# A change to a kernel

A Trainium2 kernel in raw Bass. Each change is traced through the code before it is run; then its result is given, and at the end why.

## The inputs

From the reference program:

~~~python
kernel_name = 'mk_sandwich_d1_jaxref_r8_b0f2b5'
~~~

The reference program's inputs, by name, type and shape:

~~~text
L0_attn_x: float32 [8, 256, 256]
L0_attn_Wq: float32 [256, 256]
L0_attn_Wk: float32 [256, 64]
L0_attn_Wv: float32 [256, 64]
L0_attn_Wo: float32 [256, 256]
L0_attn_b_out: float32 [256]
L0_ffn_w_router: float32 [8, 256]
L0_ffn_wg: float32 [8, 640, 256]
L0_ffn_wu: float32 [8, 640, 256]
L0_ffn_wd: float32 [8, 256, 640]
L0_ffn_sg: float32 [2, 640, 256]
L0_ffn_su: float32 [2, 640, 256]
L0_ffn_sd: float32 [2, 256, 640]
~~~

## The kernel

This version passes the check below. Parts that the changes do not touch are left out, as marked.

~~~python
from contextlib import ExitStack
import concourse.bass as bass
from concourse import mybir
F32 = mybir.dt.float32
F32R = mybir.dt.float32r
BF16 = mybir.dt.bfloat16
U32 = mybir.dt.uint32
ALU = mybir.AluOpType
ACT = mybir.ActivationFunctionType
AXX = mybir.AxisListType.X
P = 128
NB = 8
NT = 16
# ... lines 14 to 27 left out
LAST = len(CHUNKS)
# ... lines 29 to 34 left out
START = -18
LAG = 16
EARLY = 55
JOIN = 64
# ... lines 39 to 60 stand in the diff
    return [c[0] for c in CHUNKS].index(q)
def narrow(c):
    return DENSE <= c < LAST and UNITS[sequence(c) - 1][1] == 1
def wide_of(c):
# ... lines 65 to 69 left out
def splits():
    at, first = [0], {}
# ... lines 72 to 76 left out
    for q in range(1, NK + 2):
        for m in range(IC):
            use = first.get((q, m), LAST + m)
            w = max([n for n in range(min(use, LAST)) if at[n] <= at[min(use, LAST)] - AHEAD] + [DENSE - 2])
# ... lines 81 to 83 left out
            out.setdefault(c, []).append((q, m))
    return out
def plan():
    out = []
# ... lines 88 to 94 stand in the diff
                for what, at in stages.items():
# ... lines 96 to 101 stand in the diff
        for o in ORDER.split():
            if o == "2" and 0 <= n < 64:
                out.append(("pass2", n))
            if o == "x" and 0 <= n < 64:
                out.append(("exp", n))
            if o == "a":
                out.extend(("early", k) for k in firsts)
            if o == "d":
                out.extend(("tops", k) for k in firsts)
            if o == "b":
                out.extend(("late", k) for k in firsts)
            if o == "l":
                out.extend(("lates", k) for k in firsts)
            if o == "w" and 0 <= n - 2 < 64:
                out.append(("weigh", n - 2))
            if o == "W" and 0 <= n - 2 < 64 and n % 2:
# ... lines 118 to 129 stand in the diff
                        out.append(("neg", k // 4, 0))
                        halves.append([k // 4, 1])
            if o in ("m1", "m2", "m3"):
                for h in halves[:1]:
                    if h[1] == int(o[1]):
                        out.append(("neg", h[0], h[1]))
# ... lines 136 to 154 left out
    for c in range(NC + 4):
# ... lines 156 to 191 left out
        if c < NC + 1:
# ... lines 193 to 195 left out
            out.extend(("o_stats", i) for i in done)
        elif c == NC + 1:
            for t in range(4):
                out.append(("last", LAST4 + t))
            out.extend(("finish", LAST4 + t) for t in range(4))
    return out
def banks(stages):
    use, after, lates, pair, count, ring, crossed = {}, {}, {}, {}, [0] * 8, [3, 4, 5, 6], 0
# ... lines 204 to 210 stand in the diff
            for m in range(n):
                ring.remove(b + m)
                ring.append(b + m)
            if n == 2:
# ... lines 215 to 229 left out
        elif s[0] in ("rank", "token", "xt", "cross"):
# ... lines 231 to 239 left out
class Waits:
    def __init__(self, eng):
        self.eng, self.known = eng, {}
    def wait_ge(self, sem, value):
        if value > self.known.get(sem, 0):
            self.eng.wait_ge(sem, value)
            self.known[sem] = value
def build(nc, x, xt, wqkv, wo, bout, wr, wsh, wa, wb, wc, rope, cf32, cbf, crf, out):
    ctx = ExitStack()
    with ctx:
        def sem(name):
            return ctx.enter_context(nc.semaphore(name))
        def sb(name, shape, dt, stack=ctx):
            return stack.enter_context(nc.sbuf_tensor(name, shape, dt))
        PS = ctx.enter_context(nc.psum_tensor("PS", [P, 4096], F32))
        def bank(b, lo=0, hi=512):
            return PS[:, 512 * b + lo:512 * b + hi]
# ... lines 257 to 268 left out
        CF = sb("CF", [P, 512], F32)
        identf = CF[:, 0:128]
# ... lines 271 to 277 left out
        CR = sb("CR", [P, 256], BF16)
        ES = sb("ES", [P, NT, NE], F32)
        CMB = sb("CMB", [P, NT, NE], F32)
# ... lines 281 to 288 stand in the diff
        BB = sb("BB", [1, 3, 256], BF16, behind)
        BR = sb("BR", [1, 2, 256], F32, behind)
        B3 = sb("B3", [P, 256], BF16, behind)
        ones3 = sb("ones3", [P, 128], BF16, behind)
        EW = sb("EW", [P, NT, 2 * NE], F32, behind)
        behind.close()
# ... lines 295 to 297 left out
        def ab(name, shape, dt):
            return sb(name, shape, dt, att)
        QC = ab("QC", [P, 2, 32, 64], BF16)
        KC = ab("KC", [P, 2, NG, 2, 64], BF16)
        WQ = ab("WQ", [P, 2, 384], F32)
        ROPE = ab("ROPE", [P, 2, 16], F32)
        mean = ab("mean", [P, P], F32)
        RQ = ab("RQ", [P, 2, 384], F32)
        RA = ab("RA", [P, 2, 320], F32)
        RB = ab("RB", [P, 2, 320], F32)
        RR = ab("RR", [P, 2, 320], F32)
# ... lines 309 to 317 stand in the diff
        NBF = ab("NBF", [P, 2, 48], BF16)
        PF = ab("PF", [P, 3, 1536], F32)
        CB = ab("CB", [P, 166], BF16)
# ... lines 321 to 330 left out
        early = ExitStack()
# ... lines 332 to 336 left out
        late = ExitStack()
# ... lines 338 to 342 left out
        SG = sb("SG", [P, 3, 128], F32)
# ... lines 344 to 364 left out
        WIDX = sb("WIDX", [P, NK], U32)
        XG = sb("XG", [P, 2, 2, 256], F32)
        XGH = sb("XGH", [P, 2, 512], F32R)
# ... lines 368 to 379 stand in the diff
        d_sh = [sem(f"d_sh{k}") for k in range(3)]
        d_xn, d_xg, d_ys = ([sem(f"{n}{k}") for k in range(2)] for n in ("d_xn", "d_xg", "d_ys"))
        d_yg = [sem(f"d_yg{i}") for i in range(NT)]
        picked = [sem(f"picked{k}") for k in range(2)]
        dn4, l_acc = sem("dn4"), sem("l_acc")
# ... lines 385 to 391 stand in the diff
        o_st, o_mv, o_ve, o_rs, o_n, o_y = (sem(n) for n in ("o_st", "o_mv", "o_ve", "o_rs", "o_n", "o_y"))
        r_a, r_r = sem("r_a"), sem("r_r")
        q_1, q_2, q_3, q_4 = (sem(f"q_{k}") for k in range(1, 5))
        k_1, k_2, k_3, k_4, k_5 = (sem(f"k_{k}") for k in range(1, 6))
        v_1 = sem("v_1")
        n_0, n_1, n_2, n_3 = (sem(f"n_{k}") for k in range(4))
        right0, top0, laid, n_m, scored, expd, pv, sums, zeroed, ev = (sem(n) for n in ("right0", "top0", "laid", "n_m", "scored", "expd", "pv", "sums", "zeroed", "ev"))
        wrs, w_hi, w_lo, h_hi, h_lo, dn, rt, x_hi, ymix = (
            sem(n) for n in ("wrs", "w_hi", "w_lo", "h_hi", "h_lo", "dn", "rt", "x_hi", "ymix"))
        silu, rs_, w_idx, lay = sem("silu"), sem("slots"), sem("w_idx"), sem("lay")
        stages = plan()
        use, after, lates = banks(stages)
# ... lines 404 to 410 stand in the diff
                    KC[:, T, :, :, :].rearrange("p h u (s d) -> p h u s d", d=8))
        def dense(c):
            return not DENSE <= c < LAST
        def both(c, src):
            n = wide_of(c)
            if narrow(c):
                o = src[:, 0:2 * n].rearrange("p (i m f) -> p i m f", m=2, f=128)
# ... lines 418 to 423 left out
        def mixed(e, c):
            if 0 <= c:
                b, k = use["up", c, 1] if dense(c) else use["up", c]
                e.wait_ge(free[b], k)
# ... lines 428 to 435 left out
        def read(e, key):
            if key in use:
                b, k = use[key]
                e.wait_ge(free[b], k)
        def made(e, key):
            if key in use:
                b, k = use[key]
                e.wait_ge(full[b], k)
        block = ctx.enter_context(nc.Block())
        @block.tensor
        def _(eng):
            e = Waits(eng)
            def mm(o, l, r, start, stop=True):
                return eng.matmul(o, l, r, start=start, stop=stop, skip_group_check=True)
            def take(key):
                b, k = use[key]
                e.wait_ge(free[b], k - 1)
                e.wait_ge(n_m, after.get(key, 0))
                return b
            def half_turn(key, src, idn):
                c = take(key)
                for k in range(2):
                    t = eng.transpose(bank(c, 128 * k, 128 * k + 128), src[:, 128 * k:128 * k + 128], idn)
                t.then_inc(full[c], 1)
# ... lines 460 to 464 left out
            def tops(k, c, a):
                for j in range(2):
                    at = 256 * j + 128 * a
                    t = mm(bank(c, at, at + 128), heads(k, a, 0, 128)[:, j, :], side(k, a, 0, 128), False)
                return t
            def turned(n):
# ... lines 471 to 477 left out
            def early(k):
# ... lines 479 to 485 left out
            def pass2(n):
                for a in range(2):
                    e.wait_ge(d_nm[a], 16 * (n // 4 + 1))
# ... lines 489 to 493 left out
                mm(v[:, 0, :, :], side(n, 0, 128, 256), heads(n, 0, 128, 256), True).then_inc(right0, 1)
# ... lines 495 to 497 left out
                mm(o[0], side(n, 0, 0, 128), heads(n, 0, 0, 256), True).then_inc(scored, 1)
                e.wait_ge(right0, n + 1)
                mm(v[:, 1, :, :], side(n, 1, 128, 256), heads(n, 1, 128, 256), False).then_inc(scored, 1)
# ... lines 501 to 503 left out
            def late(k):
                c, f0, f1, m = lates[k]
                cs = (c, c + 1)
                e.wait_ge(free[c], f0)
                e.wait_ge(free[c + 1], f1)
# ... lines 509 to 516 left out
            def weigh(n):
# ... lines 518 to 521 left out
                if m == 0:
                    e.wait_ge(ev, h)
                for kb in range(2):
                    for r in range(4):
                        j, a = r // 2, r % 2
# ... lines 527 to 533 stand in the diff
                q, ic, n = CHUNKS[c]
                hi, lo = WH[q % 2], WL[q % 2]
                if c < 2:
                    e.wait_ge(expd, 64)
                e.wait_ge(w_lo, IC * q + ic + n)
                if dense(c):
# ... lines 540 to 542 left out
                    for m in range(2):
                        o = bank(take(("up", c, m)))
                        k6 = 0
                        for k in range(2):
                            at = 768 * ic + 256 * k + 128 * m
# ... lines 548 to 552 left out
                        t.then_inc(full[use["up", c, m][0]], 1)
# ... lines 554 to 567 left out
                else:
                    for m in range(2):
                        o = bank(b, 256 * m, 256 * m + 256)
                        k6 = 0
                        for k in range(2):
                            at = 768 * ic + 256 * k + 128 * m
# ... lines 574 to 585 left out
            def down(c):
# ... lines 587 to 591 left out
                for k in range(parts):
                    b = 4 + k // 2 if dense(c) else 4 + q % 2
                    lies = 0 if narrow(c) else k % 2
                    at = 768 * (ic + k) + 512 if narrow(c) else 768 * ic + 512
# ... lines 596 to 623 left out
            def turn_block(k):
# ... lines 625 to 627 left out
                for q in range(n):
                    for h in range(2):
                        at = 128 * n * h + 128 * q
                        t = eng.transpose(bank(c, at, at + 128), XG[:, k % 2, q, 128 * h:128 * h + 128], identf)
                t.then_inc(full[c], 1)
            for s in stages:
                what, i = s[0], s[1]
                if what == "mean":
                    e.wait_ge(zero, 1)
                    e.wait_ge(d_wq, 16)
                    c = take(s)
                    for k in range(2):
                        t = mm(bank(c, 0, 384), mean[:, :], WQ[:, k, :], k == 0, k == 1)
                    t.then_inc(full[c], 1)
# ... lines 642 to 648 stand in the diff
                    t.then_inc(full[c], 1)
                elif what == "early":
                    early(i)
                elif what == "late":
                    late(i)
                elif what == "turn":
# ... lines 655 to 657 left out
                    for T in range(2):
                        t = eng.transpose(o[0:48, 128 * T:128 * T + 128], NBF[:, T, :], ident)
                    t.then_inc(full[c], 1)
                elif what == "pass2":
# ... lines 662 to 684 stand in the diff
                    half_turn(s, YY[:, i % 2, :], identf)
                elif what == "b_route":
                    read(e, ("b_turn2", i))
                    e.wait_ge(wrs, 2)
                    c = take(s)
                    for k in range(2):
                        for a in (XH, XL):
                            t = mm(bank(c, 0, 16), a[:, k, 128 * i:128 * i + 128], WRX[:, k, :, :].rearrange("p a e -> p (a e)"),
# ... lines 693 to 700 left out
                elif what == "ring" and s[1][0] == 6:
                    e.wait_ge(ev, 32)
# ... lines 703 to 709 left out
        def _(eng):
            e = Waits(eng)
            eng.dma_start(WQ[:, :, :], wqkv.rearrange("(k p) n -> p k n", p=P)).then_inc(d_wq, 16)
            eng.dma_start(CF[:, :], cf32).then_inc(d_cf, 16)
            def copy(o, i):
                return eng.activation(o, i, ACT.Copy)
# ... lines 716 to 722 stand in the diff
                    made(e, ("f_qkv", i))
                    e.wait_ge(f_rs, i + 1)
                    e.wait_ge(r_a, i - 1)
                    e.wait_ge(v_1, i - 1)
                    eng.activation(RQ[:, i % 2, :], bank(c, 0, 384), ACT.Copy, scale=RS[:, i:i + 1]).then_inc(free[c], 1)
                elif what == "k_first":
                    T, r, vb, v, R, Rt, Q, K = parts_of(i)
                    e.wait_ge(r_r, i + 1)
                    e.wait_ge(zero, 5)
                    e.wait_ge(d_k[T], 16 * (i // 2))
                    copy(K[:, :, 0, 1:6:2, :], R[:, 32:40, :].unsqueeze(2).broadcast_to([P, 8, 3, 8])).then_inc(k_1, 1)
                elif what == "k_third":
                    T, r, vb, v, R, Rt, Q, K = parts_of(i)
                    e.wait_ge(k_2, i + 1)
                    copy(K[:, :, 0, 2:5:2, :], Rt[:, 32:40, :].unsqueeze(2).broadcast_to([P, 8, 2, 8])).then_inc(k_3, 1)
                elif what == "k_twice":
                    T = i % 2
                    e.wait_ge(k_5, i + 1)
                    copy(KC[:, T, :, 1, 0:48], KC[:, T, :, 0, 0:48]).then_inc(k_4, 1)
                elif what == "turned":
                    made(e, ("turn", i))
                    for a in range(2):
                        e.wait_ge(d_nm[a], 16 * (i - 1))
                    copy(NMT[:, i % 2, :], bank(c, 0, 128).bitcast(BF16)[0:48, :]).then_inc(free[c], 1)
                elif what == "exp":
                    e.wait_ge(scored, 2 * i + 2)
                    e.wait_ge(pv, i - 2)
                    eng.activation(PF[:, i % 3, :], PS[:, 0:1536], ACT.Exp, scale=SCALE).then_inc(expd, 1)
# ... lines 751 to 762 stand in the diff
                    e.wait_ge(d_xn[i % 2], 16 * (i // 2))
                    copy(YY[:, i % 2, :], bank(c, 0, 256)).then_inc(b_y, 1)
                    eng.activation(bank(c, 0, 256), bank(c, 0, 256), ACT.Square, accum_out=BN[:, 16 + i, 0:1]).then_inc(free[c], 1)
                elif what == "b_norm2":
                    e.wait_ge(c_nb, i + 1)
                    eng.activation(YY[:, i % 2, :], X1[:, i, :], ACT.Identity, bias=BN[:, 16 + i, 1:2], scale=RS[:, 32 + i:33 + i]).then_inc(c_x2, 1)
                elif what == "b_high":
# ... lines 770 to 772 left out
                elif what == "b_kept":
                    made(e, ("b_route", i))
                    copy(EW[:, i, :], bank(c, 0, 16)).then_inc(free[c], 1)
                elif what == "split":
# ... lines 777 to 788 left out
                    copy(WH[q % 2][:, 768 * m:768 * m + 768], RAW[raw_of(q)][:, 768 * m:768 * m + 768]).then_inc(w_hi, 1)
                elif what == "up":
# ... lines 791 to 795 left out
                    eng.activation(ss, both(i, bank(b))[0], ACT.Silu).then_inc(free[b] if dense(i) else silu, 1)
                elif what == "hh":
                    n = wide_of(i)
                    e.wait_ge(dn, i - 3)
                    if narrow(i):
                        made(e, ("cross", i))
                        copy(HH[:, i % 4, 0:n], bank(use["cross", i][0], 0, n)).then_inc(h_hi, 1)
                    else:
                        mixed(e, i)
                        copy(HH[:, i % 4, 0:n], HF[:, i % 2, 0:n]).then_inc(h_hi, 1)
                elif what == "xt":
# ... lines 807 to 810 left out
                    copy(XGH[:, i % 2, 0:n], bank(c, 0, n)).then_inc(x_hi, 1)
                elif what == "down" and not dense(i) and ends(i):
# ... lines 813 to 818 left out
                    copy(YO[:, q % 2, 0:n, :].rearrange("p q d -> p (q d)"), bank(b, 0, 256 * n)).then_inc(free[b], 1)
# ... lines 820 to 825 left out
        def _(eng):
# ... lines 827 to 829 left out
            def rope_part(i):
                T, r, vb, v, R, Rt, Q, K = parts_of(i)
# ... lines 832 to 839 left out
                eng.tensor_tensor(rb[:, :, 1, :], qk[:, :, 0, :], S[:, :, 1, :], ALU.mult).then_inc(r_a, 1)
            def first(i):
                T, r, vb, v, R, Rt, Q, K = parts_of(i)
# ... lines 843 to 845 left out
                e.wait_ge(zero, 5)
                e.wait_ge(d_q[T], 16 * (i // 2))
                eng.tensor_copy(Q[:, :, 0:3, :], R[:, 0:32, :].unsqueeze(2).broadcast_to([P, 32, 3, 8])).then_inc(q_1, 1)
            def second(i):
                T, r, vb, v, R, Rt, Q, K = parts_of(i)
# ... lines 851 to 853 left out
                eng.tensor_tensor(Rt[:, 32:40, :], R[:, 32:40, :], K[:, :, 0, 1, :], ALU.subtract).then_inc(k_2, 1)
            def third(i):
                T, r, vb, v, R, Rt, Q, K = parts_of(i)
                e.wait_ge(q_2, i + 1)
                eng.tensor_copy(Q[:, :, 3:5, :], Rt[:, 0:32, :].unsqueeze(2).broadcast_to([P, 32, 2, 8])).then_inc(q_3, 1)
                e.wait_ge(q_3, i + 1)
                eng.tensor_tensor(Q[:, :, 5, :], Rt[:, 0:32, :], Q[:, :, 3, :], ALU.subtract).then_inc(q_4, 1)
            def fourth(i):
                T, r, vb, v, R, Rt, Q, K = parts_of(i)
                e.wait_ge(k_3, i + 1)
                eng.tensor_tensor(K[:, :, 0, 0, :], Rt[:, 32:40, :], K[:, :, 0, 2, :], ALU.subtract).then_inc(k_5, 1)
            def maxima(k, part):
# ... lines 866 to 868 left out
                if part == 0:
                    c = use["early", k][0]
                    made(e, ("early", k))
                    eng.tensor_reduce(o, bank(c).rearrange("p (h t) -> p h t", t=128), AXX, ALU.max, negate=True).then_inc(free[c], 1)
                else:
                    c = lates[k][0]
# ... lines 875 to 891 stand in the diff
                    src = BO if k == 2 else WO[:, k, :]
                    eng.bn_stats(BN[:, 48 + k, :], src[:, :]).then_inc(wo_s, 1)
                    e.wait_ge(wo_s, 2 * k + 1)
                    eng.bn_aggr(MV[:, 48 + k, :], BN[:, 48 + k, :]).then_inc(wo_s, 1)
                    e.wait_ge(wo_s, 2 * k + 2)
                    eng.tensor_scalar(src[:, :], src[:, :], MV[:, 48 + k, 0:1], None, ALU.subtract, ALU.bypass).then_inc(wo_c, 1)
# ... lines 898 to 913 left out
            def pick(part, k):
# ... lines 915 to 917 left out
                sg, s1, s2 = SG[:, 0, w], SG[:, 1, w], SG[:, 2, w]
# ... lines 919 to 947 left out
            def places():
# ... lines 949 to 951 left out
                eng.scalar_tensor_tensor(out=CUM[:, :, :], in0=BASE[:, :, :], scalar=1.0 / 256, in1=NBK[:, :, :], op0=ALU.mult, op1=ALU.add).then_inc(lay, 1)
                eng.tensor_scalar(BACK1[:, 0, :], NBK[:, 0, :], 256.0, None, ALU.mult, ALU.bypass)
                eng.tensor_scalar(BACK1[:, 1, :], BASE[:, 1, :], 0.5, None, ALU.mult, ALU.bypass).then_inc(lay, 1)
                eng.tensor_tensor(SL[:, :, :], rank, BASE[:, 0, :].unsqueeze(1).broadcast_to([P, NT, NE]), ALU.add)
                e.wait_ge(lay, 3)
                eng.tensor_scalar(FST[:, 0:1], CUM[:, 0, 7:8], 2.0, float(SUB - NE), ALU.mult, ALU.max).then_inc(lay, 1)
                eng.tensor_tensor(EQ[:, :, :], rank, BACK1[:, 0, :].unsqueeze(1).broadcast_to([P, NT, NE]), ALU.is_ge).then_inc(free[c], 1)
                eng.scalar_tensor_tensor(out=BACK1[:, 2, :], in0=CUM[:, 0, :], scalar=-256.0, in1=BACK1[:, 1, :], op0=ALU.mult, op1=ALU.add).then_inc(lay, 1)
                e.wait_ge(lay, 4)
                eng.tensor_scalar(FST[:, 1:2], FST[:, 0:1], 128.0, None, ALU.mult, ALU.bypass).then_inc(lay, 1)
# ... lines 962 to 971 left out
            def choose(k):
# ... lines 973 to 1030 left out
                elif k == 13:
                    eng.tensor_tensor(GE[:, :, :, :], units.rearrange("p (w k) -> p w k", w=2).unsqueeze(3).broadcast_to([P, 2, NK, NE]),
                                      CUM[:, :, :].unsqueeze(2).broadcast_to([P, 2, NK, NE]), ALU.is_ge)
                    eng.tensor_tensor(EQ[:, :, :], EQ[:, :, :], CMB[:, :, :], ALU.mult).then_inc(rt, 1)
# ... lines 1035 to 1037 left out
                    eng.scalar_tensor_tensor(out=EB[:, 0, :], in0=EB[:, 0, :], scalar=NE - 0.5, in1=EB[:, 0, :], op0=ALU.is_lt, op1=ALU.mult).then_inc(rs_, 1)
# ... lines 1039 to 1041 left out
                    eng.tensor_scalar(EB[:, 0, :], EB[:, 0, :], float(NE - 1), float(P), ALU.min, ALU.mult).then_inc(rs_, 1)
# ... lines 1043 to 1046 left out
                elif k == 20:
                    c = use["token", 0][0]
                    made(e, ("token", 0))
                    eng.tensor_copy(IDS[:, :], bank(c, 0, 2 * SUB)).then_inc(free[c], 1)
                    e.wait_ge(free[c], use["token", 0][1])
# ... lines 1052 to 1059 left out
            def up(c):
# ... lines 1061 to 1072 left out
                eng.tensor_tensor(hf, ss, both(c, bank(b))[1], ALU.mult).then_inc(free[b], 1)
            def combine(c):
                tg = (c if c < DENSE else c - LAST) // IC
                e.wait_ge(dn, c + 1)
                for q in range(4):
# ... lines 1078 to 1085 left out
                    if q % 2:
                        t.then_inc(free[b], 1)
            def mix(i):
                tg, q = i // 4, i % 4
                b, k = use["down", IC * tg, 4 + q // 2]
                e.wait_ge(free[b], k)
                e.wait_ge(rt, 23)
                e.wait_ge(d_yg[i], 32)
                for k in range(2):
                    e.wait_ge(ymix, 2 * i + k)
                    eng.scalar_tensor_tensor(out=ACC[:, i, :], in0=YG[:, i % (NT - 1), k, :], scalar=WAB[:, k, i:i + 1], in1=ACC[:, i, :],
                                             op0=ALU.mult, op1=ALU.add).then_inc(ymix, 1)
            for s in stages:
                what, i = s[0], s[1]
                if what == "mean":
                    c = use[s][0]
                    made(e, s)
# ... lines 1103 to 1109 stand in the diff
                    eng.bn_aggr(MV[:, i, :], BN[:, i, :]).then_inc(f_mv, 1)
                elif what == "f_rope":
                    rope_part(i)
                elif what == "f_first":
                    first(i)
                elif what == "f_second":
                    second(i)
                elif what == "f_third":
                    third(i)
                elif what == "f_fourth":
                    fourth(i)
                elif what == "tops":
# ... lines 1122 to 1129 stand in the diff
                    eng.scalar_tensor_tensor(out=X1[:, i, :], in0=YY[:, i % 2, :], scalar=RS[:, 16 + i:17 + i], in1=X1[:, i, :],
                                             op0=ALU.mult, op1=ALU.add).then_inc(b_x1, 1)
                elif what == "b_stats2":
                    e.wait_ge(b_x1, i + 1)
                    eng.bn_stats(BN[:, 32 + i, :], X1[:, i, :]).then_inc(c_st, 1)
                elif what == "b_dev2":
                    e.wait_ge(c_st, i + 1)
                    eng.bn_aggr(MV[:, 32 + i, :], BN[:, 32 + i, :]).then_inc(c_mv, 1)
                elif what == "b_low":
                    c, k = use["b_turn2", i]
                    e.wait_ge(c_xh, i + 1)
                    eng.tensor_tensor(XL[:, :, 128 * i:128 * i + 128], bank(c, 0, 256).rearrange("p (k t) -> p k t", k=2),
                                      XH[:, :, 128 * i:128 * i + 128].bitcast(F32), ALU.subtract).then_inc(free[c], 1)
# ... lines 1143 to 1155 left out
                elif what == "hl":
                    n = wide_of(i)
                    e.wait_ge(h_hi, i + 1)
                    if narrow(i):
                        c = use["cross", i][0]
                        eng.tensor_tensor(HL[:, i % 4, 0:n], bank(c, 0, n), HH[:, i % 4, 0:n].bitcast(F32), ALU.subtract).then_inc(free[c], 1)
                    else:
                        eng.tensor_tensor(HL[:, i % 4, 0:n], HF[:, i % 2, 0:n], HH[:, i % 4, 0:n].bitcast(F32), ALU.subtract).then_inc(h_lo, 1)
                elif what == "xt":
# ... lines 1165 to 1167 left out
                    eng.tensor_tensor(XGL[:, i % 2, 0:n], bank(c, 0, n), XGH[:, i % 2, 0:n].bitcast(F32), ALU.subtract).then_inc(free[c], 1)
# ... lines 1169 to 1173 left out
                elif what == "o_stats":
                    q = i % 4
                    b, k = use["down", LAST + IC * (i // 4), 4 + q // 2]
                    e.wait_ge(free[b], k)
# ... lines 1178 to 1200 left out
        def _(eng):
            e = Waits(eng)
            eng.memset(mean[:, :], 1.0 / 256).then_inc(zero, 1)
            eng.memset(mhalf[:, :], -0.5)
            eng.memset(QC[:, :, :, 48:64], 0.0).then_inc(zero, 1)
            eng.memset(KC[:, :, :, :, 48:64], 0.0).then_inc(zero, 1)
            e.wait_ge(zero, 3)
            eng.memset(KC[:, :, :, :, 48:51], 1.0)
            e.wait_ge(d_cb, 16)
            for T in range(2):
                own = slice(51 + 3 * T, 54 + 3 * T)
                eng.tensor_copy(QC[:, T, :, own], CB[:, 160:163].unsqueeze(1).broadcast_to([P, 32, 3]))
                t = eng.tensor_copy(KC[:, T, :, :, own], CB[:, 163:166].unsqueeze(1).unsqueeze(2).broadcast_to([P, NG, 2, 3]))
# ... lines 1214 to 1220 stand in the diff
            e.wait_ge(zero, 8)
            eng.memset(ones3[0:3, :], 1.0).then_inc(zero, 1)
            e.wait_ge(zero, 9)
            def deviation(i, ve, rs, k):
# ... lines 1225 to 1227 left out
            def neg(m, part):
                src = NM[:, m % 2, :, :].rearrange("p t (i a) -> p t a i", a=2)
                nb = NBF[:, :, :].rearrange("p t (a s i) -> p t a s i", a=2, s=3)
                nr = NR[:, :, :].rearrange("p t (a i) -> p t a i", a=2)
                if part == 0:
# ... lines 1233 to 1236 left out
                    eng.tensor_copy(nb[:, :, :, 0, :], src).then_inc(n_0, 1)
                elif part == 1:
                    e.wait_ge(n_0, m + 1)
                    eng.tensor_tensor(nr, src, nb[:, :, :, 0, :], ALU.subtract).then_inc(n_1, 1)
# ... lines 1241 to 1280 left out
            for s in stages:
# ... lines 1282 to 1289 left out
                elif what == "f_rope":
                    T, r, vb, v, R, Rt, Q, K = parts_of(i)
# ... lines 1292 to 1294 left out
                elif what == "b_dev":
                    read(e, ("b_out", i))
                    eng.tensor_scalar(VE[:, 16 + i:17 + i], BN[:, 16 + i, 0:1], 1.0 / 256, EPS, ALU.mult, ALU.add).then_inc(b_ve, 1)
                    e.wait_ge(b_ve, i + 1)
                    eng.tensor_tensor(RS[:, 16 + i:17 + i], VE[:, 16 + i:17 + i], mhalf[:, :], ALU.pow).then_inc(b_rs, 1)
                elif what == "b_dev2":
# ... lines 1301 to 1303 left out
                    eng.tensor_scalar(BN[:, 16 + i, 1:2], MV[:, 32 + i, 0:1], RS[:, 32 + i:33 + i], -1.0, ALU.mult, ALU.mult).then_inc(c_nb, 1)
# ... lines 1305 to 1326 left out
                    eng.tensor_tensor(X1[:, i, :], X1[:, i, :], ACC[:, i, :], ALU.add).then_inc(o_y, 1)
        @block.sync
        def _(eng):
# ... lines 1330 to 1339 stand in the diff
            eng.dma_start(CB[:, :].bitcast(mybir.dt.uint16), cbf).then_inc(d_cb, 16)
            load_xt(1)
            load_x(1)
            def constants():
                eng.dma_start(WO[:, :, :], wo.rearrange("(k p) n -> p k n", p=P)).then_inc(d_wo, 16)
# ... lines 1345 to 1352 left out
            for s in stages:
# ... lines 1354 to 1360 left out
                elif what == "k":
# ... lines 1362 to 1366 left out
                    if T and b < NB - 2:
                        load_xt(b + 2)
                        load_x(b + 2)
                    if i == 1:
# ... lines 1371 to 1376 stand in the diff
                    for a in range(2):
                        eng.dma_start(QT[64 * a + 48:64 * a + 51, b % 3, 8 * h:8 * h + 8, :],
                                      NMT[24 * a:24 * a + 24, i % 2, :]).then_inc(d_nm[a], 16)
                elif what == "prepare" and i == 4:
                    e.wait_ge(wo_c, 7)
                    e.wait_ge(zero, 8)
# ... lines 1383 to 1387 left out
                elif what == "down" and not dense(i) and ends(i):
# ... lines 1389 to 1391 left out
                    e.wait_ge(free[b], k)
# ... lines 1393 to 1424 left out
def kernel(L0_attn_x, L0_attn_Wq, L0_attn_Wk, L0_attn_Wv, L0_attn_Wo, L0_attn_b_out, L0_ffn_w_router,
# ... lines 1426 to 1455 left out
    for name, a in data.items():
        a = np.ascontiguousarray(a)
        arrays["in_" + name] = a
        args.append(nc.dram_tensor("in_" + name, a.shape, mybir.dt.from_np(a.dtype), kind="ExternalInput").ap())
    args.append(nc.dram_tensor("out_0", (2048, 256), F32, kind="ExternalOutput").ap())
# ... lines 1461 to 1463 left out
~~~

## The check

Each version is built for the chip and then run in the instruction-level simulator with its race detector on. The run must end, and the outputs must be finite and agree with the reference within bounds. A version can fail by a data race, a semaphore race, a deadlock, NaN or inf, wrong values, a read of memory that it has not written, or a refusal by the build. The simulator fills memory that was never written with NaN and refuses most reads of bytes that still belong to an earlier tile.

## Change 1, to the kernel above

~~~diff
--- before.py
+++ after.py
@@ -39,22 +39,23 @@
 LAST4 = NT - 4
 SCALE = 8 ** -0.5
 NEVER = -1e30
-FRONT = {"f_stats": -94, "f_dev": -93, "f_qkv": -78, "f_taken": -79, "f_rope": -74, "f_first": -69, "f_second": -67, "f_third":
-         -63, "k_first": -67, "k_third": -64, "f_fourth": -61, "k_twice": -59, "q": -59, "k": -57}
-FRONT0 = {"f_stats": -102, "f_dev": -93, "f_qkv": -79, "f_taken": -79, "f_rope": -80, "f_first": -73, "f_second": -72,
-          "f_third": -67, "k_first": -71, "k_third": -68, "f_fourth": -65, "k_twice": -63, "q": -67, "k": -67}
-FRONT1 = {"f_stats": -98, "f_dev": -96, "f_qkv": -78, "f_taken": -79, "f_rope": -79, "f_first": -79, "f_second": -73, "f_third":
-          -69, "k_first": -73, "k_third": -70, "f_fourth": -67, "k_twice": -65, "q": -61, "k": -60}
-BACK = {"b_turn": 47, "b_turned": 45, "b_out": 53, "b_taken": 53, "b_dev": 55, "b_add": 57, "b_stats2": 61, "b_dev2": 63,
-        "b_norm2": 65, "b_turn2": 70, "b_high": 70, "b_low": 68, "b_route": 75, "b_kept": 75}
-ORDER = "a 2 x b d l s0 s1 m0 s2 w v W V t m1 m2 m3 s3 T"
+FRONT = {"f_stats": -101, "f_dev": -97, "f_qkv": -77, "f_taken": -77,
+         "f_rope": -75, "f_first": -69, "f_second": -67, "f_third": -65, "k_first": -69, "k_third": -66, "f_fourth": -63, "k_twice": -61, "q": -58, "k": -57}
+FRONT0 = {"f_stats": -101, "f_dev": -97, "f_qkv": -77, "f_taken": -77,
+         "f_rope": -75, "f_first": -69, "f_second": -67, "f_third": -65, "k_first": -69, "k_third": -66, "f_fourth": -63, "k_twice": -61, "q": -58, "k": -57}
+FRONT1 = {"f_stats": -101, "f_dev": -97, "f_qkv": -77, "f_taken": -77,
+         "f_rope": -75, "f_first": -69, "f_second": -67, "f_third": -65, "k_first": -69, "k_third": -66, "f_fourth": -63, "k_twice": -61, "q": -58, "k": -57}
+BACK = {"b_out": 51, "b_taken": 51, "b_dev": 53, "b_add": 58, "b_stats2": 58,
+        "b_dev2": 58, "b_norm2": 63, "b_turn2": 68, "b_high": 68, "b_low": 70, "b_route": 73, "b_kept": 73}
+TURN = {"fetch": 27, "invert": 32, "store": 33, "spread": 36, "divide": 40}
+ORDER = "a 2 x s0 d s1 b l s2 v m0 t T w W m1 m2 m3 s3"
 PICKS = ((0, 14), (14, 2))
-TAILS = (3, 2, 1, 2, 2, 3, 1, 1, 3, 3, 1, 2, 1, 3)
-RANK, TOKEN, ROWS0 = 11, 18, 19.0
-PICK = {3: [(0, 0)], 4: [(0, 1)], 5: [(0, 2), (0, 3), (0, 4)], 6: [(0, 5), (0, 6)], 7: [(0, 7), (0, 8)], 8: [(0, 9), (1, 0), (1,
-        1)], 9: [(1, 2), (1, 3), (1, 4), (1, 5), (1, 6), (1, 7), (1, 8), (1, 9)]}
-CHOOSE = {9: [0], 10: [1, 2, 3, 4, 5, 6, 7], 11: [8], 12: [9, 10, 11, 12], 13: [13, 14], 14: [15], 15: [16, 17, 18], 16: [19],
-          17: [20], 18: [21, 22]}
+TAILS = (2,) * 14
+RANK, TOKEN, ROWS0 = 10, 17, 19.5
+PICK = {4: [(0, k) for k in range(5)], 5: [(0, 5), (0, 6)], 6: [(0, 7), (0, 8)], 7: [(0, 9)],
+        8: [(1, k) for k in range(10)]}
+CHOOSE = {9: (0, 1, 2), 11: (3, 4, 5, 6, 7, 8, 9), 12: (10, 11, 12), 13: (13, 14, 15), 14: (16, 17), 15: (18, 19),
+          17: (20,), 18: (21, 22)}
 def sequence(c):
     return CHUNKS[c][0]
 def first_of(q):
@@ -88,7 +89,7 @@
     ahead = {}
     for n in range(64):
         ahead.setdefault(n - min(LEAD, LEAD + n // 2), []).append(n)
-    halves, turns, turned, pairs, divided = [], [], [], [], []
+    halves, turns, turned, pairs = [], [], [], []
     def sides(n):
         for b in range(NB):
             for stages, lag in (((FRONT0, FRONT1)[b] if b < 2 else FRONT, LAG), (BACK, 16)):
@@ -96,6 +97,9 @@
                     for T in range(2):
                         if n == max(32 * b + at + lag * T, 4 * START):
                             out.append((what, 2 * b + T))
+        for what, at in TURN.items():
+            if (n - at) % 16 == 0 and 0 <= (n - at) // 16 < NT:
+                out.append((what, (n - at) // 16))
     out.append(("mean", 0))
     def step(n):
         firsts = ahead.get(n, [])
@@ -118,12 +122,8 @@
                 out.append(("weighed", (n - 2) // 2))
                 pairs.append((n - 2) // 2)
             if o == "v":
-                out.extend(("back", k) for k in pairs)
-                divided.extend(pairs)
+                out.extend(("moved", k) for k in pairs)
                 pairs.clear()
-            if o == "V":
-                out.extend(("divide", k) for k in divided)
-                divided.clear()
             if o == "m0":
                 for k in firsts:
                     if k % 4 == 3:
@@ -204,7 +204,7 @@
     for s in stages:
         if s[0] == "ring":
             ring = list(s[1])
-        elif s[0] in ("mean", "f_qkv", "early", "late", "turn", "back", "b_turn", "b_out", "b_turn2", "b_route"):
+        elif s[0] in ("mean", "f_qkv", "early", "late", "turn", "b_out", "b_turn2", "b_route"):
             n = 2 if s[0] == "late" else 1
             b = min((b for b in ring if b + n - 1 in ring), key=lambda b: max(ring.index(b + m) for m in range(n)))
             wide = max(pair.get(b + m, 0) for m in range(n))
@@ -281,8 +281,8 @@
         WRF = sb("WRF", [P, 16], F32)
         WRX = sb("WRX", [P, 2, 2, 8], F32R)
         behind = ExitStack()
-        CTX = sb("CTX", [P, 2, 2, 256], F32, behind)
-        CTT = sb("CTT", [P, 2, 256], F32, behind)
+        CV = sb("CV", [P, 2, 2, 256], F32, behind)
+        CS = sb("CS", [P, 2, 256], F32, behind)
         YY = sb("YY", [P, 2, 256], F32, behind)
         BO = sb("BO", [P, 256], F32, behind)
         WO = sb("WO", [P, 2, 256], F32, behind)
@@ -309,9 +309,9 @@
         RT = ab("RT", [P, 2, 320], F32)
         QT = ab("QT", [P, 3, 16, 256], BF16)
         KT = ab("KT", [P, 3, NG, 256], BF16)
-        VZ = ab("VZ", [P, 4, 2, 4, 96], F32)
+        VZ = ab("VZ", [P, 4, 2, 4, 64], F32)
         YC = ab("YC", [P, 2, 256], F32)
-        RC = ab("RC", [P, 2, 8], F32)
+        RC = ab("RC", [P, 2, 32], F32)
         NMT = ab("NMT", [48, 2, 256], BF16)
         NM = ab("NM", [P, 2, 2, 16], F32)
         NR = ab("NR", [P, 2, 16], F32)
@@ -368,12 +368,15 @@
         XGL = sb("XGL", [P, 2, 512], F32R)
         YO = sb("YO", [P, 2, 2, 256], F32)
         XN2 = nc.dram_tensor("xn2", (NT * P, 256), F32, kind="Internal").ap()
+        YD = nc.dram_tensor("yd", (2, 2, P, 256), F32, kind="Internal").ap()
+        RD = nc.dram_tensor("rd", (2, P, 32), F32, kind="Internal").ap()
         YS = nc.dram_tensor("ys", (SUB * P, 256), F32, kind="Internal").ap()
         full = [sem(f"full{b}") for b in range(8)]
         free = [sem(f"free{b}") for b in range(8)]
-        d_x = [sem(f"d_x{b}") for b in range(NB)]
+        d_x = [sem(f"d_x{b}") for b in range(4)]
         d_q, d_k = ([sem(f"d_{n}{T}") for T in range(2)] for n in "qk")
-        d_nm = [sem(f"d_nm{a}") for a in range(2)]
+        d_nm, d_yd, d_cv, d_rc, d_rd, d_cs = ([sem(f"{n}{a}") for a in range(2)] for n in ("d_nm", "d_yd", "d_cv", "d_rc", "d_rd", "d_cs"))
+        divided = sem("divided")
         d_cf, d_wq, d_rp, d_cb, d_wo, d_bo, d_wr, d_cr, d_out = (
             sem(n) for n in ("d_cf", "d_wq", "d_rp", "d_cb", "d_wo", "d_bo", "d_wr", "d_cr", "d_out"))
         d_raw = [[sem(f"d_raw{r}{k}") for k in range(3)] for r in range(2)]
@@ -385,7 +388,7 @@
         zero = sem("zero")
         wo_s, wo_c, d_b3 = sem("wo_s"), sem("wo_c"), sem("d_b3")
         f_st, f_mv, f_ve, f_rs = (sem(n) for n in ("f_st", "f_mv", "f_ve", "f_rs"))
-        d_xt = [sem(f"d_xt{b}") for b in range(NB)]
+        d_xt = [sem(f"d_xt{b}") for b in range(4)]
         centred = sem("centred")
         b_y, b_ve, b_rs, b_x1 = (sem(n) for n in ("b_y", "b_ve", "b_rs", "b_x1"))
         c_st, c_mv, c_ve, c_rs, c_x2, c_xh, c_nb = (sem(n) for n in ("c_st", "c_mv", "c_ve", "c_rs", "c_x2", "c_xh", "c_nb"))
@@ -404,7 +407,7 @@
         def parts_of(i):
             T = i % 2
             r = RQ[:, T, :]
-            return (T, r, VZ[:, (i // 2) % 4, T, :, :].rearrange("p a (m x) -> p a m x", x=48), r[:, 320:384].rearrange("p (a m d) -> p a m d", m=2, d=8),
+            return (T, r, VZ[:, (i // 2) % 4, T, :, :].rearrange("p a (m x) -> p a m x", x=32), r[:, 320:384].rearrange("p (a m d) -> p a m d", m=2, d=8),
                     RR[:, i % 2, :].rearrange("p (h d) -> p h d", d=8),
                     RT[:, i % 2, :].rearrange("p (h d) -> p h d", d=8),
                     QC[:, T, :, :].rearrange("p h (s d) -> p h s d", d=8),
@@ -527,7 +530,7 @@
                         at = 1024 + 256 * a + 128 * j if kb else 512 * a + 256 * j
                         n_q = 128 if kb else 256
                         o = PS[32 * r:32 * r + 32, 512 * 7 + 128 * kb:512 * 7 + 256]
-                        t = mm(o, VZ[:, b % 4, kb, g // 2, 32 * m:32 * m + 32], PF[:, n % 3, at:at + n_q],
+                        t = mm(o, VZ[:, b % 4, kb, g // 2, 16 * m:16 * m + 32], PF[:, n % 3, at:at + n_q],
                                m + kb == 0, m == 1 and kb == 1)
                 t.then_inc(pv, 1)
             def up(c):
@@ -642,7 +645,7 @@
                 elif what == "f_qkv":
                     e.wait_ge(centred, 1)
                     read(e, ("mean", 0))
-                    e.wait_ge(d_xt[i // 2], 16)
+                    e.wait_ge(d_xt[i // 2 % 4], 16 * (i // 8 + 1))
                     c = take(s)
                     for k in range(2):
                         t = mm(bank(c, 0, 384), XT[:, k, 128 * i:128 * i + 128], WQ[:, k, :], k == 0, k == 1)
@@ -662,23 +665,15 @@
                     pass2(i)
                 elif what == "weigh":
                     weigh(i)
-                elif what == "back":
-                    e.wait_ge(ev, i + 1)
-                    e.wait_ge(d_cf, 16)
-                    half_turn(s, YC[:, i % 2, :], identf)
-                elif what == "b_turn":
-                    for k in range(4):
-                        read(e, ("back", 4 * (i // 2) + k))
-                    half_turn(s, CTX[:, i // 2 % 2, i % 2, :], identf)
                 elif what == "b_out":
-                    read(e, ("b_turn", i))
+                    e.wait_ge(divided, 2 * (i // 2) + 2)
                     e.wait_ge(wo_c, 2)
                     e.wait_ge(d_b3, 48)
                     e.wait_ge(zero, 9)
                     c = take(s)
                     mm(bank(c, 0, 256), ones3[:, :], B3[:, :], True, False)
                     for k in range(2):
-                        t = mm(bank(c, 0, 256), CTT[:, i % 2, 128 * k:128 * k + 128], WO[:, k, :], False, k == 1)
+                        t = mm(bank(c, 0, 256), CV[:, i // 2 % 2, k, 128 * (i % 2):128 * (i % 2) + 128], WO[:, k, :], False, k == 1)
                     t.then_inc(full[c], 1)
                 elif what == "b_turn2":
                     e.wait_ge(c_x2, i + 1)
@@ -716,7 +711,7 @@
             for s in stages:
                 what, i = s[0], s[1]
                 made_by = {"f_taken": "f_qkv", "turned": "turn",
-                           "b_turned": "b_turn", "b_taken": "b_out", "b_high": "b_turn2", "b_kept": "b_route", "xt": "xt"}.get(what)
+                           "b_taken": "b_out", "b_high": "b_turn2", "b_kept": "b_route", "xt": "xt"}.get(what)
                 if made_by:
                     c, k = use[made_by, i]
                 if what == "f_taken":
@@ -751,12 +746,8 @@
                 elif what == "weighed":
                     h = i
                     e.wait_ge(pv, 2 * h + 2)
-                    made(e, ("back", h - 2))
+                    e.wait_ge(d_yd[h % 2], 16 * (h // 2))
                     copy(YC[:, h % 2, :], bank(7, 0, 256)).then_inc(ev, 1)
-                elif what == "b_turned":
-                    made(e, ("b_turn", i))
-                    made(e, ("b_out", i - 2))
-                    copy(CTT[:, i % 2, :], bank(c, 0, 256)).then_inc(free[c], 1)
                 elif what == "b_taken":
                     made(e, ("b_out", i))
                     made(e, ("b_turn2", i - 2))
@@ -875,17 +866,6 @@
                     e.wait_ge(laid, 2 * k + 2)
                     eng.tensor_reduce(o.rearrange("p (j a) -> p a j", a=2), bank(c, 0, 1024).rearrange("p (a j t) -> p a j t", a=2, j=2),
                                       AXX, ALU.max, negate=True).then_inc(n_m, 1)
-            def divide(k):
-                b, a = k // 4, k % 4
-                c = use["back", k][0]
-                src = bank(c, 0, 256).rearrange("p (t h x) -> p t h x", t=2, x=16)
-                made(e, ("back", k))
-                read(e, ("back", k - 1))
-                eng.reciprocal(RC[:, :, :], src[:, :, :, 8]).then_inc(sums, 1)
-                made(e, ("b_turn", 2 * b - 3))
-                e.wait_ge(sums, k + 1)
-                eng.tensor_tensor(CTX[:, b % 2, :, 64 * a:64 * a + 64].rearrange("p t (h d) -> p t h d", d=8), src[:, :, :, 0:8],
-                                  RC[:, :, :].unsqueeze(3).broadcast_to([P, 2, 8, 8]), ALU.mult).then_inc(free[c], 1)
             def prepare(k):
                 if k < 3:
                     e.wait_ge(d_bo if k == 2 else d_wo, 16)
@@ -1103,7 +1083,7 @@
                     for k in range(2):
                         eng.tensor_tensor(WQ[:, k, :], WQ[:, k, :], bank(c, 0, 384), ALU.subtract).then_inc((centred, free[c])[k], 1)
                 elif what == "f_stats":
-                    e.wait_ge(d_x[i // 2], 16)
+                    e.wait_ge(d_x[i // 2 % 4], 16 * (i // 8 + 1))
                     eng.bn_stats(BN[:, i, :], X1[:, i, :]).then_inc(f_st, 1)
                 elif what == "f_dev":
                     e.wait_ge(f_st, i + 1)
@@ -1122,8 +1102,14 @@
                     maxima(i, 0)
                 elif what == "lates":
                     maxima(i, 1)
+                elif what == "invert":
+                    e.wait_ge(d_rc[i % 2], 16 * (i // 2 + 1))
+                    eng.reciprocal(RC[:, i % 2, :], RC[:, i % 2, :]).then_inc(sums, 1)
                 elif what == "divide":
-                    divide(i)
+                    e.wait_ge(d_cs[i % 2], 16 * (i // 2 + 1))
+                    e.wait_ge(d_cv[i % 2], 16 * (i // 2 + 1))
+                    v = CV[:, i // 2 % 2, i % 2, :]
+                    eng.tensor_tensor(v, v, CS[:, i % 2, :], ALU.mult).then_inc(divided, 1)
                 elif what == "b_add":
                     e.wait_ge(b_rs, i + 1)
                     e.wait_ge(b_y, i + 1)
@@ -1214,7 +1200,7 @@
             t.then_inc(zero, 1)
             eng.memset(VZ[:, :, :, :, :], 0.0).then_inc(zero, 1)
             e.wait_ge(zero, 5)
-            eng.memset(VZ[:, :, :, :, :].rearrange("p b k a (m x) -> p (b k a m) x", x=48)[:, :, 8:9], 1.0).then_inc(zero, 1)
+            eng.memset(VZ[:, :, :, :, :].rearrange("p b k a (m x) -> p (b k a m) x", x=32)[:, :, 8:9], 1.0).then_inc(zero, 1)
             e.wait_ge(zero, 6)
             eng.memset(ones3[:, :], 0.0).then_inc(zero, 1)
             eng.memset(B3[:, :], 0.0).then_inc(zero, 1)
@@ -1330,10 +1316,10 @@
             e = Waits(eng)
             def load_x(b):
                 eng.dma_start(X1[:, 2 * b:2 * b + 2, :],
-                              x[256 * b:256 * b + 256, :].rearrange("(t p) d -> p t d", p=P)).then_inc(d_x[b], 16)
+                              x[256 * b:256 * b + 256, :].rearrange("(t p) d -> p t d", p=P)).then_inc(d_x[b % 4], 16)
             def load_xt(b):
                 eng.dma_start(XT[:, :, 256 * b:256 * b + 256],
-                              xt[:, 256 * b:256 * b + 256].rearrange("(k p) t -> p k t", p=P)).then_inc(d_xt[b], 16)
+                              xt[:, 256 * b:256 * b + 256].rearrange("(k p) t -> p k t", p=P)).then_inc(d_xt[b % 4], 16)
             load_xt(0)
             load_x(0)
             eng.dma_start(ROPE[:, :, :], rope).then_inc(d_rp, 16)
@@ -1371,6 +1357,28 @@
                         constants()
                     elif i == 5:
                         shared(0, 0)
+                elif what == "moved":
+                    K, h = i // 2, i % 2
+                    e.wait_ge(ev, i + 1)
+                    for d in (d_cv, d_rc):
+                        e.wait_ge(d[K % 2], 16 * (K // 2))
+                    eng.dma_start(YD[K % 2, h], YC[:, h, :]).then_inc(d_yd[h], 16)
+                elif what == "fetch":
+                    rows = YD[i % 2].rearrange("h (g x) t -> (h g) x t", x=16)
+                    for d in d_yd:
+                        e.wait_ge(d, 16 * (i + 1))
+                    e.wait_ge(d_rd[i % 2], 16 * (i // 2))
+                    eng.dma_start(RC[:, i % 2, :], rows[:, 8, :].rearrange("h (c t) -> h c t", c=8)).then_inc(d_rc[i % 2], 16)
+                    made(e, ("b_out", 2 * (i // 2) - 3))
+                    eng.dma_start(CV[:, i // 2 % 2, i % 2, :], rows[:, 0:8, :]).then_inc(d_cv[i % 2], 16)
+                elif what == "store":
+                    e.wait_ge(sums, i + 1)
+                    e.wait_ge(d_cs[i % 2], 16 * (i // 2))
+                    eng.dma_start(RD[i % 2], RC[:, i % 2, :]).then_inc(d_rd[i % 2], 16)
+                elif what == "spread":
+                    e.wait_ge(d_rd[i % 2], 16 * (i // 2 + 1))
+                    e.wait_ge(divided, i - 1)
+                    eng.dma_start(CS[:, i % 2, :], RD[i % 2].rearrange("(h c) t -> h (c t)", c=8).unsqueeze(1).broadcast_to([16, 8, 256])).then_inc(d_cs[i % 2], 16)
                 elif what == "turned":
                     b, h = i // 2, i % 2
                     read(e, ("turn", i))
~~~

### Trace

1. The hunks, in order.
 - Stage tables: FRONT*, BACK, ORDER, PICK, CHOOSE, TAILS, RANK, TOKEN and ROWS0 get new numbers. A new TURN holds fetch 27, invert 32, store 33, spread 36, divide 40. BACK loses b_turn and b_turned.
 - `plan`: `divided` list dropped; `sides` emits the TURN stages; "v" emits `moved`; "V" is gone.
 - `banks`: "back" and "b_turn" take no PSUM bank.
 - SBUF: CTX and CTT become CV and CS; VZ inner 96 to 64; RC inner 8 to 32.
 - DRAM YD and RD are added. d_x and d_xt become 4 each. New semaphores are d_yd, d_cv, d_rc, d_rd, d_cs and divided.
 - `parts_of` and the ones memset use x=32; `weigh` slices VZ at 16*m.
 - Tensor: f_qkv waits modulo 4; back and b_turn removed; b_out waits `divided` and reads CV.
 - Scalar: weighed waits d_yd; b_turned removed.
 - Vector: old divide removed; invert and new divide added; f_stats waits modulo 4.
 - Sync: loads use b % 4; moved, fetch, store and spread added.

2. VZ layout. Per m, v lies at 32m..32m+7 and the one at 32m+8. `16 * m:16 * m + 32` gives 0:32 for m=0 (v at output row 0, one at 8) and 16:48 for m=1 (v at output row 16, one at 24). The other columns are zeros from the VZ memset. Row 47 is within 64. The output layout is two heads of 16 rows per 32-row group, so this closes.

3. Do the DRAM views put the right channel on the right partition? YD[i%2] is [2,128,256]; `"h (g x) t -> (h g) x t"` has h stride 32768 = 8 * 4096, so the merge is exact. `rows[:, 0:8, :]` gives 16*8 = 128 rows, with channel 64h+8g+x. CV half K%2 therefore holds channels 128(K%2) onward, matching `WO[:, k, :]`. Row 8 is the sum: [16,256] split to [16,8,32] fills RC's 128 x 32. RD read back as (h c) t to h (c t) restores [16,256], broadcast over 8 rows to CS. Differing shapes with equal counts are also used by the printed QT from NMT DMA (3x8x256 from 24x256). Values close.

4. Can YC or YD be overwritten too soon? weighed(h) waits d_yd[h%2] >= 16*(h//2). For h=2 that is 16, so moved(0) has landed; for h=31 it is 240, so moved(29) has. moved(4) (K=2) waits d_cv[0] and d_rc[0] >= 16, which is fetch(0). moved(30) (K=15) waits 112 on slot 1, fetches 1..13. Closed by these waits.

5. Can fetch(0)'s `d_yd >= 16` be filled by a later moved? moved(2) waits `ev >= 3`, and weighed(2) first waited d_yd[0] >= 16. Only one DMA per semaphore is in flight, so the Trainium skill's warning about two DMAs sharing one semaphore is met. d_cv and d_rc are chained through moved(2K). d_rd: store(i) follows invert(i), which follows fetch(i), which waits d_rd >= 16*(i//2). d_cs: store(i) waits 16*(i//2), and spread(i) waits that store. No semaphore race here.

6. RC, CS and CV reuse. RC: fetch(2) waits d_rd[0] >= 16, so store(0) has read it. RD: store(2) waits d_cs[0] >= 16. CS: spread(2) waits `divided >= 1`, which is divide(0). CV: fetch(4) and fetch(5) (b=2) wait made b_out(1). Matmuls complete in program order by the Trainium skill's TensorE page, so b_out(0) is done as well. These close.

7. Loads: d_x[0] counts loads 0 and 4; f_stats(8) waits 32. Load 4 is issued at the sync stage k of b=2, T=1, long after f_stats(0) has consumed load 0 in the dependency chain of k. d_xt is alike.

8. Stage order for the new pipe. `32*b + at` for eight batches and `4 * START` set side slots at four per step (s0..s3). The handler of "s0".."s3" is left out, but these two expressions fix the scale. For K=0 the last weigh is n=3, emitted in step 5; W in step 5 appends pair 1. "v" precedes "W" in ORDER, so moved(1) comes in step 6, after s2 (slot 26). fetch(0) is at slot 27, s3 of step 6, just behind it. Is any fetch ahead of its moved? For K=15: pair 31 in step 65, moved(31) in step 66, fetch(15) at slot 267 = step 66 s3. Sync order closes.

9. Where does b_out stand against the divides it needs? `e.wait_ge(divided, 2 * (i // 2) + 2)` makes b_out(0) need 2, i.e. divide(0) and divide(1). divide(0) is at slot 40, divide(1) at 40+16 = 56. b_out(0) is at slot 51, step 12 s3. In general b_out(2b) is at 32b+51 and divide(2b+1) at 32b+56, so TensorE meets the wait five slots before VectorE meets the divide in the shared stage list. Being on different engines, this is harmless only if VectorE can reach slot 56 without TensorE work listed after slot 51.

10. VectorE between slots 51 and 56 runs all of step 13. ORDER gives "a" (early) and then "d" (tops) there, ahead of divide(1) in step 14 s0. `ahead` puts one k in each step, since min(LEAD, LEAD + n//2) is LEAD. LEAD's value is left out, but k=0 must fall at a step no earlier than START = -18, so LEAD is at most 18 and step 13 has a k. tops calls `maxima(k, 0)`, which does `made(e, ("early", k))`. TensorE issues early(k) in "a" of step 13, behind b_out(0) of step 12.

11. Cycle: TensorE stands at b_out(0) for divided = 2. VectorE stands at tops(13+LEAD) for early(13+LEAD), which TensorE has not reached. divide(1) is behind tops in VectorE's program, and `divided` stays at 1. Could the early result be already counted in full[bank]? `use` gives that call its own ordinal, and only the TensorE `then_inc` for that ordinal, also issued behind b_out(0), brings full to it. The wait cannot pass.

12. A second loop meets the same place. FRONT f_qkv and f_taken of b=4 fall at 128-77 = 51. `sides` walks b=0 first, so b_out(0) and b_taken(0) precede f_qkv(8) and f_taken(8). f_rope(8), at 128-75 = 53, is ahead of divide(1) on VectorE and consumes RQ made by f_taken(8). Its exact wait is left out, but the dependence points the same way.

13. Does sync rescue it? spread(1) at slot 52 can supply d_cs[1], yet VectorE is not at divide(1), so nothing raises `divided`. Before the change b_out had no wait on a VectorE stage listed later: its b_turn came at slot 47, after back and divide of pair 3 in step 9.

14. Space: VZ falls by 4*2*4*32*4 = 4096 bytes and RC grows by 192. CV and CS keep the old sizes. The new operands are SBUF or DRAM for DMA and SBUF for VectorE, all legal.

15. Weighing: buffers, layouts and semaphore counts of the DRAM turn hold. The stage order does not. b_out(0) waits for divide(1), which VectorE reaches only after tops, which needs TensorE work behind b_out(0). The cycle is met in the first batch and does not depend on timing. The remaining doubt is the unseen slot handler. The forecast is a deadlock.

Verdict before the run: it deadlocks (chance of passing: 8 in 100).

### Result

The version deadlocked.

~~~text
DeadlockException: Deadlock detected!
simulate(): machine quiescent with 18 timeline(s) still parked — deadlock:
  core 0 I-10639: parked on SemWait { wait: SyncWait { sync_type: semaphore, id: 232, ant_name: Some("expd"), wait_mode: sem_ge_imm, wait_value: Some(14), wait_reg: None }, receive_overhead_ns: 35 }
  core 0 I-11846: parked on SemWait { wait: SyncWait { sync_type: semaphore, id: 114, ant_name: Some("free6"), wait_mode: sem_ge_imm, wait_value: Some(16), wait_reg: None }, receive_overhead_ns: 0 }
  core 0 I-6551: parked on SemWait { wait: SyncWait { sync_type: semaphore, id: 106, ant_name: Some("full6"), wait_mode: sem_ge_imm, wait_value: Some(15), wait_reg: None }, receive_overhead_ns: 8 }
  core 0 I-765: parked on SemWait { wait: SyncWait { sync_type: semaphore, id: 136, ant_name: Some("divided"), wait_mode: sem_ge_imm, wait_value: Some(2), wait_reg: None }, receive_overhead_ns: 12 }
  core 0 I-8387: parked on SemWait { wait: SyncWait { sync_type: semaphore, id: 103, ant_name: Some("full3"), wait_mode: sem_ge_imm, wait_value: Some(4), wait_reg: None }, receive_overhead_ns: 7 }
[cut]
~~~

## Trying a fix

Steps 9 to 11 found it: `divided` parked at 2 is b_out(0) lacking divide(1); full3 at 4 is likely the `tops` wait. The message is cut. A repair must list b_out after slot 32b+56, with b_taken and b_dev behind it; fetch cannot precede its moved.

~~~diff
--- before.py
+++ after.py
@@ -46,5 +46,5 @@
 FRONT1 = {"f_stats": -101, "f_dev": -97, "f_qkv": -77, "f_taken": -77,
          "f_rope": -75, "f_first": -69, "f_second": -67, "f_third": -65, "k_first": -69, "k_third": -66, "f_fourth": -63, "k_twice": -61, "q": -58, "k": -57}
-BACK = {"b_out": 51, "b_taken": 51, "b_dev": 53, "b_add": 58, "b_stats2": 58,
+BACK = {"b_out": 57, "b_taken": 57, "b_dev": 57, "b_add": 58, "b_stats2": 58,
         "b_dev2": 58, "b_norm2": 63, "b_turn2": 68, "b_high": 68, "b_low": 70, "b_route": 73, "b_kept": 73}
 TURN = {"fetch": 27, "invert": 32, "store": 33, "spread": 36, "divide": 40}
~~~

b_out(2b) now stands at 32b+57, one slot behind divide(2b+1), and b_taken and b_dev follow it in the table's order, still ahead of b_add at 58. Every printed producer in this chain then precedes its consumer. Stages from b_add onward keep their slots, so picking is not delayed. The risks are a changed bank assignment for b_out and a later fault in the left-out tail that the deadlock hid. A pass is more likely than not. Chance of passing: 77 in 100.

The patched version failed with a data race.

~~~text
RaceCondition: Single-core race (core 0)
READ(CF) without proper synchronization with prior op WRITE(CF) that updates d_cf to 16, but this READ only waited on d_cf >= 0. The prior op is SDMA packets on HWDGE queue of Activation (qActDynamicHW) engines 0,1,2,3,4,5,6,7,8,9,10,11,12,13,14,15 (#1 on engine 0).
Prior Instruction I-6404 : ACT DMACopy out=[dt.float32@CF_set:[[512, 128], [1, 512]]] in=[dt.float32@in_cf32_set:[[512, 128], [1, 512]]] queue=qActDynamicHW mode=Copy oob_is_err=True cce_op=AluOpType.bypass single_packet=False ant_dge_precooked=True  update:S[d_cf]+=16
Current Instruction I-959 :  PE Matmult wait:S[n_m]>=24 out=[dt.float32@PS_set+1536:[[4096, 128], [1, 128]]] in=[dt.float32@CF_set:[[512, 128], [1, 128]], dt.float32@YY_set:[[512, 128], [1, 128]]] start_tensor_calc=True stop_tensor_calc=True is_transpose=True tile_size=(128, 128) tile_position=(0, 0) 
~~~

### A second try, on top of the first

The first try removed the deadlock: TensorE now passes b_out(0) and meets a fault it hid. I-959 is a PE transpose of YY that reads columns 0 to 127 of CF, which is `identf`, so it is the `half_turn` of b_turn2. Its `n_m` wait of 24 comes from `take`. I-6404 is Activation's load of CF, raising `d_cf` to 16; the read is ordered behind `d_cf` 0 only. Change 1 removed the "back" branch, whose `e.wait_ge(d_cf, 16)` stood earlier in TensorE's program and covered b_turn2 too. The c_x2 wait shows that YY is made, not that CF has landed. A repair can put the wait before TensorE's first use of `identf`. `turn_block` also reads `identf`, later in the same program, so that one wait serves it.

~~~diff
--- before.py
+++ after.py
@@ -678,4 +678,5 @@
                 elif what == "b_turn2":
                     e.wait_ge(c_x2, i + 1)
+                    e.wait_ge(d_cf, 16)
                     half_turn(s, YY[:, i % 2, :], identf)
                 elif what == "b_route":
~~~

The load is the only printed increment of `d_cf`, is issued at the start of Activation's program and waits for nothing, so 16 is reached and no cycle is added. Every later TensorE use of CF follows the wait. The risk is another ordering that the removed stages gave, above all around RC and YC, which lie in the attention space and may be overlaid by left-out allocations while the last DRAM turns still run. That keeps the forecast moderate. Chance of passing: 66 in 100.

The patched version passed the check.

The second run shows that TensorE gets past `b_out(0)`. The last run, which ends, shows that the deadlock is gone and that the wait ends the race; the patched version was not run on a chip. Both patches cure, and most of the change stays. `b_out` and `b_taken` give up six slots and `b_dev` four, next to an unchanged `b_add` at 58. The overlay of RC and YC in the forecast was a guess at left-out lines. Moving `b_dev` was not tested alone. The first try's "must list b_out after slot 32b+56" is too strong: `divide` could instead be listed ahead of 32b+51, behind its own `fetch`, `invert`, `store` and `spread`. That was not run.

## Why change 1 failed

Two rules decide the case, both from the code. A wait in one engine's program must not need work that another engine lists behind a wait for something that the first does only afterwards. And where a later access, on the same engine or behind its semaphores, relied on a wait that was deleted with a stage, that order must be given in another way.

The old kernel kept both. For pair 3, `back` and `divide` stood in step 10, ahead of `b_turn` at slot 47. The `back` branch waited for CF before any `b_turn2`.

A chip would hang too on the first fault, as the Trainium skill's page on debugging hangs says of unsatisfiable semaphore waits; not run.

The trace in hindsight. Steps 9 to 11 decided the deadlock and named its real cause. One detail in step 13 is false: `back` and `divide` of pair 3 stood in step 10 of the old list, not step 9, because "v" came before "W". Both are still ahead of `b_turn` at slot 47 in step 11, so its conclusion stands.

Step 8 rested on the left-out slot handler, with four slots per step; the deadlock message agrees with a stop between steps 12 and 13. Step 12 rested on the left-out wait of `f_rope`, which no run settles.

One fault was passed over. Step 1 lists `back` as removed, but no step asks which later TensorE reads its `d_cf` wait covered. The deadlock hid this, and the second run showed that nothing else ordered the read of `identf` in `b_turn2`.

To carry over. When a stage gains a wait on work by another engine in a shared stage list, compare the slot of the last producer needed (here the second half's, 16 slots later) with the consumer's slot, and check what the producer's engine must pass in between. When a stage is deleted, list its waits and find the later accesses, on that engine or behind its semaphores, which relied on them.
